# A change to a kernel

A Trainium2 kernel in raw Bass. Each change is traced through the code before it is run; then its result is given, and at the end why.

## The inputs

From the reference program:

~~~python
kernel_name = 'mk_gnn_preln_d4_gnn_r64_111ab1'
~~~

The reference program's inputs, by name, type and shape:

~~~text
x: float32 [100000, 64]
src: int32 [50000]
dst: int32 [50000]
edge_type_16: int32 [50000]
L0_gnn_weight: float32 [16, 64, 64]
L1_gnn_Wl: float32 [3, 64, 64]
L1_gnn_Wr: float32 [3, 64, 64]
L1_gnn_b: float32 [3, 64]
L2_gnn_weight1: float32 [64, 64]
L2_gnn_weight2: float32 [64, 64]
L3_gnn_Wl1: float32 [128, 64]
L3_gnn_bl1: float32 [128]
L3_gnn_Wr1: float32 [128, 64]
L3_gnn_br1: float32 [128]
L3_gnn_att1: float32 [4, 32]
L3_gnn_bias1: float32 [128]
L3_gnn_Wl2: float32 [64, 128]
L3_gnn_bl2: float32 [64]
L3_gnn_Wr2: float32 [64, 128]
L3_gnn_br2: float32 [64]
L3_gnn_att2: float32 [1, 64]
L3_gnn_bias2: float32 [64]
~~~

## The kernel

This version passes the check below. Parts that the changes do not touch are left out, as marked.

~~~python
from contextlib import ExitStack
import numpy as np
import concourse.bass as bass
from concourse import mybir
ALU = mybir.AluOpType
ACT = mybir.ActivationFunctionType
F32 = mybir.dt.float32
F16 = mybir.dt.float16
I32 = mybir.dt.int32
AX_X = mybir.AxisListType.X
P = 128
N = 100000
E = 50000
D = 64
D2 = 2 * D
C = 28
CHUNKS = 14
TURNS = CHUNKS // 2
TILES = C * CHUNKS
ROWS = P * TILES
G4 = 4
GROUPS = C // G4
PC = 14
PCHUNKS = TILES // PC
NP_ = 125
NT = N // NP_
NC = 20
NCHUNKS = NT // NC
NGROUPS = NC // G4
RELS = 16
HEADS = 4
HI = (N >> 8) + 1
LOB = 2
# ... lines 34 to 42 left out
 MISS, SCR, CNT_C) = range(18)
IX_FT, IX_FTG, IX_LASTQ, IX_LAST, IX_OUT, SCR_I, SCR_J, NEG = range(8)
class Chain:
    def __init__(self, eng, sem):
        self.eng, self.sem, self.n = eng, sem, 0
    def reset(self):
        if self.n:
            self.eng.wait_ge(self.sem, 1)
        self.eng.sem_clear(self.sem)
        self.n = 0
    def __call__(self, ins):
        self.n += 1
        ins.then_inc(self.sem, 1)
        self.eng.wait_ge(self.sem, self.n)
def build_program(nc, x, src, dst, etype, w0, wl, wr, wb, w1, w2, gwl1, gbl1, gwr1, gbr1, gatt1, gbias1,
                  gwl2, gbl2, gwr2, gbr2, gatt2, gbias2, out):
    with ExitStack() as ctx:
        def sb(name, shape, dt=F32):
            return ctx.enter_context(nc.sbuf_tensor(name, shape, dt))
        def dram(name, shape, dt=F32):
            return nc.dram_tensor(name, shape, dt, kind="Internal").ap()
        def rows(name, width=D):
            return dram(name, [P, TILES * width])
        def by_row(t, width=D):
            return t.rearrange("p (t f) -> (p t) f", f=width)
        xsrc, xdst = rows("x_of_src"), rows("x_of_dst")
        lone = [rows(f"lone_state{k}") for k in range(4)]
# ... lines 70 to 84 left out
        etf = edges("etf")
        tmp = edges("tmp")
        srci, dsti = edges("srci", I32), edges("dsti", I32)
        srcq, dstq = edges("srcq", I32), edges("dstq", I32)
        EE = sb("EE", [P, 3 * HEADS, TILES])
        Ea, Eb, Ec = EE[:, 0:HEADS, :], EE[:, HEADS:2 * HEADS, :], EE[:, 2 * HEADS:, :]
        G = sb("G", [P, 2, C * D])
        XB = sb("XB", [P, 2, C * D])
        HH = sb("HH", [P, 2, C * D2])
        R = sb("R", [P, 2, C * D2])
        O = sb("O", [P, 2, C * D2])
        PG = sb("PG", [P, 2, PC * D])
        AT = sb("AT", [P, 2, 512])
        SX = sb("SX", [P, 2, 1024])
        XC = sb("XC", [P, C * D])
        SQ = sb("SQ", [P, C * D])
        IW = sb("IW", [P, 2, C], I32)
        st = sb("st", [P, 4, C])
        fw = sb("fw", [P, 2, 6, HCOLS])
# ... lines 104 to 110 stand in the diff
        W0 = sb("W0", [P, RELS // 2, D])
        WD = sb("WD", [P, 3, D])
        WS = sb("WS", [P, 3, D2])
        W12 = sb("W12", [P, D])
        WG1 = sb("WG1", [P, 2 * D2])
        WG2 = sb("WG2", [P, D2])
        BS = sb("BS", [1, 3, D2])
        BG2 = sb("BG2", [1, D2])
        ATTD = sb("ATTD", [P, HEADS])
        bl1b = sb("bl1b", [P, D2])
        lastb = sb("lastb", [P, D])
        blc = sb("blc", [P, 2])
        bsc = sb("bsc", [P, 4])
        attb2 = sb("attb2", [P, D])
        bias1c = sb("bias1c", [P, 1])
        bias2b = sb("bias2b", [P, D])
# ... lines 127 to 132 left out
        PS = ctx.enter_context(nc.psum_tensor("PS", [P, 8, 512], F32))
        def sem(name):
            return ctx.enter_context(nc.semaphore(name))
        bar = sem("phase_ended")
        chv, cha, chp = sem("dve_step"), sem("act_step"), sem("pool_step")
        s_fill, s_const = sem("fills_made"), sem("constants_made")
        s_in, s_w = sem("indices_loaded"), sem("weights_loaded")
        s_line, s_shift = sem("dst_line_stored"), sem("shifted_dst_loaded")
        s_keys = sem("index_columns_made")
        s_cols = sem("partition_columns_made")
        s_trans = sem("setup_products_made")
        s_hot, s_binned, s_bins, s_info = sem("one_hots_made"), sem("one_hots_used"), sem("bins_made"), sem("node_info_stored")
        s_pg, s_pst, s_infog = [sem("x_rows_gathered0"), sem("x_rows_gathered1")], [sem("x_rows_stored0"), sem("x_rows_stored1")], sem("info_gathered")
        s_infoc = sem("info_copied")
        s_xc, s_sq, s_var, s_std = sem("ln_centred"), sem("ln_squared"), sem("ln_variance"), sem("ln_deviation")
        s_ld, s_st = [sem("loaded0"), sem("loaded1")], [sem("stored0"), sem("stored1")]
        s_turned, s_copied = sem("groups_transposed"), sem("transposed_copied")
        s_mult, s_out = sem("groups_multiplied"), sem("products_copied")
        s_ready, s_done = sem("chunk_ready"), sem("chunk_done")
        s_carry = sem("carry_multiplied")
        s_ldg = [sem("defaults_loaded0"), sem("defaults_loaded1")]
        s_g = [sem("gathered0"), sem("gathered1")]
        s_scan = sem("chunk_scanned")
        s_patch, s_patched = sem("patch_rows_gathered"), sem("patch_rows_scattered")
        s_prep, s_lone = sem("prep_step"), sem("lone_xl2_stored")
        s_exp, s_elu = sem("exponentials_made"), sem("elu_made")
        s_sums, s_leaky, s_scored = sem("score_sums_copied"), sem("leaky_made"), sem("groups_scored")
        s_sm = sem("softmax_step")
        s_last = sem("last_tails_known")
        s_scan2 = sem("dst_rows_spread")
        s_tot = [sem("totals_stored0"), sem("totals_stored1")]
        s_left = sem("left_halves_copied")
# ... lines 165 to 180 stand in the diff
            normed = k >= 2
            plan(layer, ldg=TURNS * 16, ld=(1 + normed) * TURNS * 16, st=(1 + normed) * TURNS * 16, tot=TURNS * 16, gath=TURNS * 16 * C,
                 scan=CHUNKS, ready=CHUNKS + 1, group=GROUPS * CHUNKS + 1, done=(CHUNKS + 1) * normed, ln=normed * (CHUNKS + 1), carry=1,
                 patch=(2 + normed) * 16, patched=(1 + normed) * 16)
        plan("att1", ldg=TURNS * 16, ld=TURNS * 16, st=TURNS * 16, gath=TURNS * 16 * C, ready=CHUNKS, group=GROUPS * CHUNKS, patch=16)
        plan("sum1", ld=TURNS * 16, st=TURNS * 16, scan=CHUNKS, ready=CHUNKS + 1, group=GROUPS * CHUNKS + 1, carry=1,
             patch=16, patched=32)
        plan("att2", ldg=TURNS * 16, ld=TURNS * 16, st=TURNS * 16, gath=TURNS * 16 * C, done=CHUNKS, patch=16)
        plan("sum2", ld=2 * TURNS * 16, st=TURNS * 16, scan=CHUNKS, ready=CHUNKS, carry=1, patch=32, patched=16)
        BAR = {name: n for n, name in enumerate(["setup", "bins", "source", "dest", "nodes", "prep"])}
        for name in LAYERS:
# ... lines 192 to 195 left out
        AHEAD = 2
# ... lines 197 to 199 left out
        def over(ap, n):
            return ap.unsqueeze(2).broadcast_to([ap.shape[0], ap.shape[1], n])
        def cut(ap, n=D):
            return ap.rearrange("p (m n) -> p m n", n=n)
        def paired(eng, turns, body, start=0):
            with eng.Fori(start, turns) as it:
                for b in range(2):
                    body(2 * it + b, it, b)
        class Barrier:
            def __init__(self, eng):
                self.eng, self.n = eng, 0
# ... lines 211 to 218 left out
        def _(sp):
# ... lines 220 to 223 left out
            for to, of in ((dsti, dst), (srci, src), (tmp[:].bitcast(I32), etype)):
                sp.dma_start(to[0:FULL, :], of[0:FULL * TILES].rearrange("(p t) -> p t", t=TILES)).then_inc(s_in, 16)
                sp.dma_start(to[FULL:P, 0:REST], of[FULL * TILES:E].rearrange("(p t) -> p t", p=1)).then_inc(s_in, 16)
# ... lines 227 to 256 left out
            def streams(phase, chunks, loads, stores, begin=None):
# ... lines 258 to 269 left out
                def turn(i, it, b):
                    store(i, it, b)
                    load(i + 2, it + 1, b)
# ... lines 273 to 280 left out
            CD = C * D
# ... lines 282 to 297 left out
            def layer_streams(phase, early, late, stores, early_free, finished, c_of=lambda i: i, totals=None):
# ... lines 299 to 312 left out
                def turn(i, it, b):
                    store(i, it, b)
                    load_early(i + 2, it + 1, b)
                    load_late(i + 2, it + 1, b)
# ... lines 317 to 411 left out
        def _(pool):
# ... lines 413 to 433 left out
            for which, (idx, to) in enumerate(((srci, xsrc), (dsti, xdst))):
                def turn(it, b, first):
                    step.reset()
                    if not first:
                        pool.wait_ge(s_pst[b], 16 * (it + which * (PCHUNKS // 2)))
                    step(pool.tensor_copy(IW[:, b, 0:PC], idx[:, bass.ds((2 * it + b) * PC, PC)]))
                    for j in range(PC):
                        gather(PG[:, b, j * D:(j + 1) * D], x, IW[:, b, j:j + 1], N - 1, s_pg[b])
                    pool.wait_ge(s_pg[b], 16 * PC * (it + 1 + which * (PCHUNKS // 2)))
                    pool.wait_ge(chp, 1)
                    pool.dma_start(chunk(to, 2 * it + b, PC * D), PG[:, b, :]).then_inc(s_pst[b], 16)
# ... lines 445 to 468 left out
            def gathers(phase, table_, to):
                def turn(i, it, b):
                    step.reset()
                    pool.wait_ge(s_ldg[b], before[phase, "ldg"] + 16 * (it + 1))
                    c = i if phase in LAYERS else i * (-1) + (CHUNKS - 1)
                    step(pool.tensor_copy(IW[:, b, :], srcq[:, bass.ds(c * C, C)]))
                    for j in range(C):
                        gather(to(b, j), table_, IW[:, b, j:j + 1], ROWS - 1, s_g[b])
# ... lines 477 to 481 left out
            for k, layer in enumerate(LAYERS):
# ... lines 483 to 488 left out
                if normed:
                    gather(XB[:, 0, 0:D], by_row(resid[k - 2]), at_tail, ROWS - 1, s_patch)
                    pool.wait_ge(s_done, before[layer, "done"] + CHUNKS + 1)
                else:
                    pool.wait_ge(s_out, before[layer, "group"] + AHEAD + GROUPS * CHUNKS + 1)
# ... lines 494 to 501 left out
            pool.wait_ge(s_out, before["sum1", "group"] + AHEAD + GROUPS * CHUNKS + 1)
# ... lines 503 to 508 left out
            def output(i, it, b):
                step.reset()
                pool.wait_ge(s_ready, before["sum2", "ready"] + 1 + i)
# ... lines 512 to 522 left out
        def _(dve):
            step = Chain(dve, chv)
            barrier = Barrier(dve)
            cast, tt, ts = dve.tensor_copy, dve.tensor_tensor, dve.tensor_scalar
            def col(k):
                return cols[:, k:k + 1]
            def coli(k):
                return colsi[:, k:k + 1]
            step(dve.memset(zeroh[:], 0.0))
            step(dve.memset(ones[:], 1.0))
            step(dve.memset(epsc[:], EPS))
            step(dve.memset(HH[:], 0.0))
# ... lines 535 to 541 stand in the diff
            acc_f = O[:, 0, 2 * TILES:3 * TILES]
            fields = {}
            for k, (key, q) in enumerate(((srci, srcq), (dsti, dstq))):
                hi_f, lo_f = EE[:, 3 + 2 * k, :], EE[:, 4 + 2 * k, :]
                fields[k] = (hi_f, lo_f)
                step(ts(scr_i, key[:], 8, None, ALU.logical_shift_right))
                step(cast(hi_f, scr_i))
                step(ts(scr_i, key[:], 255, None, ALU.bitwise_and))
                step(cast(lo_f, scr_i))
                step(ts(scr_i, key[:], 127, None, ALU.bitwise_and))
                step(cast(scr_f, scr_i))
                step(dve.scalar_tensor_tensor(out=acc_f, in0=scr_f, scalar=float(LOB * HI), in1=hi_f, op0=ALU.mult, op1=ALU.add))
# ... lines 554 to 633 left out
            with dve.Fori(0, HTURNS) as it:
                for b in range(2):
# ... lines 636 to 639 left out
                    for k in range(HCOLS):
# ... lines 641 to 646 left out
                        last = ts(o[:, 3 * h1 + 256:], iota_h[:, 0:256], sc[3], None, ALU.is_equal)
                    last.then_inc(s_hot, 1)
# ... lines 649 to 657 left out
            def norm(x_in, h_out, n, ln, parts=P):
                xc, sq = cut(XC[0:parts, 0:n * D]), cut(SQ[0:parts, 0:n * D])
                mean, var, dev, inv = (st[0:parts, k, 0:n] for k in range(4))
                step(dve.tensor_reduce(mean, cut(x_in), AX_X, ALU.add))
                step(ts(mean, mean, 1.0 / D, None, ALU.mult))
                tt(xc, cut(x_in), over(mean, D), ALU.subtract).then_inc(s_xc, 1)
                dve.wait_ge(s_sq, ln)
                dve.tensor_reduce(var, sq, AX_X, ALU.add).then_inc(s_var, 1)
                dve.wait_ge(s_std, ln)
                step(dve.reciprocal(inv, dev))
                return dve.scalar_tensor_tensor(out=cut(h_out), in0=xc, scalar=0.0, in1=over(inv, D), op0=ALU.max, op1=ALU.mult)
            def scans(out_, in_, flags, initial, width, n=C, backward=False):
                order = slice(None, None, -1) if backward else slice(None)
                for f in range(width):
                    last = dve.tensor_tensor_scan(out=out_[:, order, f], data0=flags[:, order], data1=in_[:, order, f],
                                                  initial=initial[:, f:f + 1], op0=ALU.mult, op1=ALU.add)
                return last
            CD = C * D
# ... lines 676 to 700 stand in the diff
            barrier()
            def dest(i, it, b):
                step.reset()
                dve.wait_ge(s_ld[b], before["dest", "ld"] + 32 * (it + 1))
                step(tt(cut(SQ[:]), VB[:].unsqueeze(1).broadcast_to([P, C, D]), over(first_tail[:, bass.ds(i * C, C)], D), ALU.mult))
                step(tt(XB[:, b, :], XB[:, b, :], R[:, b, 0:CD], ALU.add))
                step(tt(XB[:, b, :], XB[:, b, :], SQ[:], ALU.add))
                norm(XB[:, b, :], G[:, b, :], C, before["dest", "ln"] + 1 + i).then_inc(s_done, 1)
# ... lines 709 to 723 stand in the diff
            step(ts(tmp[:], EE[:, 0, :], 0.0, FAR, ALU.is_equal, ALU.mult))
            step(ts(EE[:, 0, :], EE[:, 0, :], 1.0, None, ALU.subtract))
            step(tt(tmp[:], tmp[:], EE[:, 0, :], ALU.add))
            step(cast(srcq[:], tmp[:]))
            step(cast(EE[:, 2, :], dsti[:]))
            step(tt(EE[:, 2, :], EE[:, 2, :], tail[:], ALU.mult))
            step(dve.scalar_tensor_tensor(out=EE[:, 2, :], in0=rest[:], scalar=FAR, in1=EE[:, 2, :], op0=ALU.mult, op1=ALU.add))
            step(cast(dstq[:], EE[:, 2, :]))
            step(ts(EE[:, 1, :], EE[:, 1, :], 1.0, None, ALU.max))
            ts(EE[:, 5, :], EE[:, 5, :], 1.0, None, ALU.max).then_inc(s_prep, 1)
            dve.wait_ge(s_patch, 16)
            step(ts(cols[:, SCR:SCR + 1], PG[:, 0, 0:1], 1.0, 0.0, ALU.subtract, ALU.max))
            cast(coli(IX_LAST), cols[:, SCR:SCR + 1]).then_inc(s_last, 1)
# ... lines 737 to 743 left out
            tt(col(SCR), col(SCR), bias1c[:], ALU.max).then_inc(s_prep, 1)
            dve.wait_ge(s_carry, before["prep", "carry"] + 1)
# ... lines 746 to 760 left out
            def new_state(k, layer, i, b, n):
                o, xb = O[:, b, 0:n * D], XB[:, b, 0:n * D]
# ... lines 763 to 767 left out
                norm(xb, o, n, before[layer, "ln"] + 1 + i).then_inc(s_done, 1)
            for b in range(2):
                dve.sem_inc(s_tot[b], 16)
            for k, layer in enumerate(LAYERS):
                normed = k >= 2
                def gathered(i, it, b):
# ... lines 774 to 779 left out
                    scans(cut(R[:, b, 0:CD]), cut(G[:, b, :]), same[:, bass.ds(i * C, C)], R[:, 1 - b, CD - D:CD], D).then_inc(s_scan, 1)
# ... lines 781 to 788 left out
                if normed:
                    gathered(0, 0, 0)
                    state(0, 0, 0)
                    def turn(i, it, b, next_it):
                        gathered(i + 1, next_it, 1 - b)
                        finish(i, it, b)
                        state(i + 1, next_it, 1 - b)
# ... lines 796 to 800 left out
                else:
                    def turn(i, it, b):
                        gathered(i, it, b)
                        state(i, it, b)
# ... lines 805 to 852 left out
            def back(i):
# ... lines 854 to 856 left out
            def spread(phase, i, it, b, to, initial):
                dve.wait_ge(s_ld[b], before[phase, "ld"] + 16 * (it + 1))
                at = bass.ds(back(i) * C, C)
                step(tt(cut(XB[:, b, :]), cut(XB[:, b, :]), over(tail[:, at], D), ALU.mult))
                step(cast(st[:, 0, :], rest[:, at]))
                return scans(to, cut(XB[:, b, :]), st[:, 0, :], initial, D, backward=True)
# ... lines 863 to 948 left out
            def weighted2(i, it, b):
                step.reset()
                dve.wait_ge(s_ld[b], before["sum2", "ld"] + 32 * (it + 1))
                at = bass.ds(i * C, C)
                step(tt(cut(G[:, b, :]), cut(G[:, b, :]), over(Eb[:, 0, at], D), ALU.mult))
                scans(cut(R[:, b, 0:CD]), cut(G[:, b, :]), same[:, at], R[:, 1 - b, CD - D:CD], D).then_inc(s_scan, 1)
                dve.wait_ge(s_scan, before["sum2", "scan"] + 1 + i)
                result(R[:, b, 0:CD], O[:, b, 0:CD], XB[:, b, :], C, over(Ec[:, 0, at], D)).then_inc(s_ready, 1)
# ... lines 957 to 960 left out
            dve.wait_ge(s_carry, before["sum2", "carry"] + 1)
            step(tt(R[:, 0, 0:D], R[:, 0, 0:D], PS[:, 3, 0:D], ALU.add))
            result(R[:, 0, 0:D], O[:, 0, 0:D], XB[:, 0, 0:D], 1, over(tz[:, 5, 0:1], D)).then_inc(s_sm, 1)
            barrier()
        @block.tensor
        def _(pe):
# ... lines 967 to 970 left out
            pe.matmul(PS[:, 0, 0:P], cols[:, DF:DF + 1].broadcast_to([P, P]), ident[:], start=True, stop=True).then_inc(s_trans, 1)
            pe.wait_ge(s_w, 16 * WEIGHT_LOADS)
            pe.transpose(PS[:, 1, 0:P], SQ[:, 0:D2], ident[:]).then_inc(s_trans, 1)
            pe.transpose(PS[:, 1, P:2 * P], SQ[:, D2:2 * D2], ident[:]).then_inc(s_trans, 1)
# ... lines 975 to 985 left out
            with pe.Fori(0, HTURNS) as it:
                for b in range(2):
                    hot = Rh[:, b, 0:HCOLS * HSLOT].rearrange("p (k s) -> p k s", k=HCOLS)
                    pe.wait_ge(s_hot, 2 * it + b + 1)
                    for k in range(HCOLS):
                        o = hot[:, k, :]
                        for l in range(LOB):
                            lo_src = o[:, 3 * h1 + l * P:3 * h1 + (l + 1) * P]
                            lo_dst = o[:, 3 * h1 + 256 + l * P:3 * h1 + 256 + (l + 1) * P]
                            pe.matmul(PS[:, l, 0:h1], lo_src, o[:, 0:h1], start=False, stop=False, skip_group_check=True)
                            pe.matmul(PS[:, LOB + l, 0:h1], lo_dst, o[:, h1:2 * h1], start=False, stop=False, skip_group_check=True)
                            last = pe.matmul(PS[:, 2 * LOB + l, 0:h1], lo_dst, o[:, 2 * h1:3 * h1], start=False, stop=False, skip_group_check=True)
                    last.then_inc(s_binned, 1)
            for k in range(3 * LOB):
# ... lines 1000 to 1074 stand in the diff
            pe.matmul(PS[:, 3, 0:D], cols[:, SCR:SCR + 1].broadcast_to([P, P]), WG2[:, 0:D], start=True, stop=False)
            pe.matmul(PS[:, 3, 0:D], ones[:], BG2[:, 0:D], start=False, stop=True).then_inc(s_carry, 1)
            barrier()
            def turn(phase, i, b, g, n=G4, freed=None):
                pe.wait_ge(s_ready, before[phase, "ready"] + 1 + i)
                if 2 <= g < GROUPS:
                    pe.wait_ge(*(freed(i, g - 2) if freed else (s_copied, before[phase, "group"] + GROUPS * i + g - 1)))
                k = (g + b * GROUPS) % 2
                for q in range(n):
                    last = pe.transpose(PS[:, 4 + k, q * P:(q + 1) * P], HH[:, b, (g * G4 + q) * D2:(g * G4 + q + 1) * D2], ident[:])
                last.then_inc(s_turned, 1)
            def multiply(phase, i, b, g, weights, bias, width, n=G4, to_bank=None, ready=None):
                k = (g + b * GROUPS) % 2
                at = before[phase, "group"] + GROUPS * i + g
                if ready is None:
                    pe.wait_ge(s_copied, before[phase, "group"] + GROUPS * i + g + 1)
                else:
                    pe.wait_ge(*ready(i, g))
                pe.wait_ge(s_out, at + 1)
                for q in range(n):
                    if width == 2 * D2:
                        to = PS[:, 2 * k + q // 2, (q % 2) * width:(q % 2 + 1) * width]
                    else:
                        to = PS[:, 6 + k, q * width:(q + 1) * width]
                    last = pe.matmul(to, AT[:, k, q * P:(q + 1) * P], weights, start=True, stop=bias is None, skip_group_check=True)
                    if bias is not None:
                        last = pe.matmul(to, ones[:], bias, start=False, stop=True, skip_group_check=True)
                last.then_inc(s_mult, 1)
# ... lines 1103 to 1110 left out
            def carry(phase, width, at):
                pe.matmul(PS[:, 3, 0:width], CARRY[:], R[:, 1, at - width:at], start=True, stop=True).then_inc(s_carry, 1)
# ... lines 1113 to 1120 left out
            def sums1(i, b, g):
                k = (g + b * GROUPS) % 2
                at = before["att1", "group"] + GROUPS * i + g
                pe.wait_ge(s_copied, at + 1)
                pe.wait_ge(s_out, at + 1)
                pe.matmul(PS[:, k, :], WG1[:, 0:D2], AT[:, k, :], start=True, stop=True, skip_group_check=True)
                for q in range(G4):
                    last = pe.matmul(PS[:, 6 + k, q * P:(q + 1) * P], AT[:, k, q * P:(q + 1) * P], WG1[:, D2:], start=True, stop=True,
                                     skip_group_check=True)
                last.then_inc(s_mult, 1)
            def scored1(i, b, g):
                k = (g + b * GROUPS) % 2
                pe.wait_ge(s_leaky, GROUPS * i + g + 1)
                for q in range(G4):
                    at = (g * G4 + q) * HEADS
                    last = pe.matmul(PS[:, 2 + b, at:at + HEADS], SX[:, k, q * P:(q + 1) * P], ATTD[:], start=True, stop=True,
                                     skip_group_check=True)
                last.then_inc(s_scored, 1)
# ... lines 1139 to 1149 left out
            def softmax(heads, at):
                pe.wait_ge(s_sm, at + 1)
                for k in range(2):
                    last = pe.transpose(PS[0:heads, 0, k * P:(k + 1) * P], tz[:, k, 0:heads], ident[:])
                last.then_inc(s_sm, 1)
                pe.wait_ge(s_sm, at + 3)
                for k in range(2):
                    last = pe.transpose(PS[:, 1, k * HEADS:k * HEADS + heads], rowz[0:heads, 4 + k, :], ident[0:heads, 0:heads])
                last.then_inc(s_sm, 1)
# ... lines 1159 to 1163 left out
            ready = lambda i, g: (s_elu, GROUPS * i + g + 1 + AHEAD)
# ... lines 1165 to 1169 left out
            barrier()
            barrier()
            softmax(1, 8)
            barrier()
            barrier()
            carry("sum2", D, C * D)
            barrier()
        @block.scalar
        def _(act):
            barrier = Barrier(act)
            act.wait_ge(s_keys, 3)
# ... lines 1181 to 1250 stand in the diff
            act.activation(rs_dst[:], EE[:, 5, :], ACT.Sqrt)
            act.wait_ge(s_last, 1)
            act.activation(cols[:, SCR:SCR + 1], bias1c[:], ACT.Exp).then_inc(s_prep, 1)
            barrier()
            def copy(phase, i, b, g, n=G4):
                k = (g + b * GROUPS) % 2
                at = before[phase, "group"] + GROUPS * i + g
                act.wait_ge(s_turned, at + 1)
                act.wait_ge(s_mult, at + 1)
                act.copy(AT[:, k, 0:n * P], PS[:, 4 + k, 0:n * P]).then_inc(s_copied, 1)
            def multiplied(phase, i, g):
                act.wait_ge(s_mult, before[phase, "group"] + GROUPS * i + g + 1 + AHEAD)
            def out_rows(func):
                def put(phase, i, b, g, n=G4):
                    k = (g + b * GROUPS) % 2
                    multiplied(phase, i, g)
                    act.activation(O[:, b, g * 256:g * 256 + n * D], PS[:, 6 + k, 0:n * D], func).then_inc(s_out, 1)
# ... lines 1268 to 1288 left out
            def score_sums(phase, i, b, g):
# ... lines 1290 to 1293 left out
                act.activation(SX[:, k, 0:512], PS[:, k, :], ACT.Identity, bias=blc[:, 0:1]).then_inc(s_sums, 1)
            put_scores = products("att1", copy, score_sums)
            def scores1(i, it, b):
                act.wait_ge(s_g[b], before["att1", "gath"] + 16 * C * (it + 1))
                act.copy(cut(HH[:, b, :], D2)[:, :, 0:D], cut(G[:, b, :])).then_inc(s_left, 1)
# ... lines 1299 to 1341 left out
def kernel(**inputs):
# ... lines 1343 to 1345 left out
    arrays, args = {}, []
    for name in _INS:
        a = np.ascontiguousarray(inputs[name])
        arrays[f"in_{name}"] = a
        args.append(nc.dram_tensor(f"in_{name}", a.shape, mybir.dt.from_np(a.dtype), kind="ExternalInput").ap())
# ... lines 1351 to 1353 left out
~~~

## The check

Each version is built for the chip and then run in the instruction-level simulator with its race detector on. The run must end, and the outputs must be finite and agree with the reference within bounds. A version can fail by a data race, a semaphore race, a deadlock, NaN or inf, wrong values, a read of memory that it has not written, or a refusal by the build. The simulator fills memory that was never written with NaN and refuses most reads of bytes that still belong to an earlier tile.

## Change 1, to the kernel above

~~~diff
--- before.py
+++ after.py
@@ -104,7 +104,7 @@
         info = XC[:, 0:LOB * HI * 2].rearrange("p (l h c) -> p l h c", l=LOB, c=2)
         ident = sb("ident", [P, P])
         iota_h = sb("iota_h", [P, HI + 1], F16)
-        iota_r = sb("iota_r", [P, RELS])
+        relc = sb("relc", [P, RELS // 2])
         ones = sb("ones", [1, P])
         zeroh = sb("zeroh", [P, 512], F16)
         epsc = sb("epsc", [P, 1])
@@ -165,16 +165,32 @@
         s_rows = [sem("second_operands_stored0"), sem("second_operands_stored1")]
         SM_STEPS = 17
         s_sc = [sem("output_rows_scattered0"), sem("output_rows_scattered1")]
-        s_mask, s_mturned = sem("masked_rows_made"), sem("masked_rows_transposed")
-        s_mcopied, s_mmult, s_mout = sem("masked_copied"), sem("messages_multiplied"), sem("messages_copied")
+        s_turnedh = sem("turned_rows_copied")
+        s_spread, s_mask = sem("rows_and_types_turned"), sem("masks_made")
+        s_mmult, s_mout = sem("messages_multiplied"), sem("messages_copied")
+        s_lmade, s_lput = sem("lone_units_made"), sem("lone_units_copied")
+        def lone_units(groups, backs):
+            stages = [("turn", 0, 0)] + [("step", k, k + 1) for k in range(3)] + [("back", k, k + 2) for k in backs]
+            return [(stage, k, v - lag) for v in range(groups + 4) for stage, k, lag in stages if 0 <= v - lag < groups]
+        def made_from(unit):
+            stage, k, g = unit
+            return {"step": ("step", k - 1, g) if k else ("turn", 0, g), "back": ("step", k, g)}[stage]
+        SRC_UNITS, NODE_UNITS = lone_units(GROUPS, range(3)), lone_units(NGROUPS, [2])
+        SRC_RING, NODE_RING = 2, 5
+        CREDIT = 5
+        PAIRS = C // 2
+        SRC_AT = [O[:, k, C * D:C * D + 1024] for k in range(2)]
+        NODE_AT = [SX[:, k, :] for k in range(2)]
+        MASKED = [SX[:].rearrange("p b n -> p (b n)"), EE[:, 6:, :].rearrange("p k t -> p (k t)")[:, 0:2048]]
+        TY = [tmp[:, b * C:(b + 1) * C] for b in range(2)]
         counts, before = {}, {}
         def plan(phase, **adds):
             for name, n in adds.items():
                 before[phase, name] = counts.get(name, 0)
                 counts[name] = counts.get(name, 0) + n
-        plan("source", ld=TURNS * 16, st=5 * TURNS * 16, ln=2 * CHUNKS, group=3 * GROUPS * CHUNKS, ready=CHUNKS, done=CHUNKS, carry=1)
+        plan("source", ld=TURNS * 16, st=5 * TURNS * 16, ln=2 * CHUNKS, lone=len(SRC_UNITS) * CHUNKS, ready=CHUNKS, done=CHUNKS, carry=1)
         plan("dest", ld=2 * TURNS * 16, st=2 * TURNS * 16, ln=CHUNKS, done=CHUNKS)
-        plan("nodes", ld=NCHUNKS // 2 * 16, st=NCHUNKS // 2 * 16, ln=NCHUNKS, group=3 * NGROUPS * NCHUNKS, ready=NCHUNKS, done=NCHUNKS)
+        plan("nodes", ld=NCHUNKS // 2 * 16, st=NCHUNKS // 2 * 16, ln=NCHUNKS, lone=len(NODE_UNITS) * NCHUNKS, ready=NCHUNKS, done=NCHUNKS)
         plan("prep", patch=16, carry=1)
         LAYERS = [f"layer{k}" for k in range(4)]
         for k, layer in enumerate(LAYERS):
@@ -535,7 +551,9 @@
             step(dve.memset(R[:], 0.0))
             dve.wait_ge(s_const, 5)
             step(cast(iota_h[:], XC[:, 0:HI + 1].bitcast(I32)))
-            step(cast(iota_r[:], XC[:, 0:RELS].bitcast(I32)))
+            step(cast(relc[:], XC[:, 0:RELS // 2].bitcast(I32)))
+            step(ts(relc[0:D], relc[0:D], 2.0, None, ALU.mult))
+            step(ts(relc[D:P], relc[D:P], 2.0, 1.0, ALU.mult, ALU.add))
             dve.wait_ge(s_in, 16 * 6)
             step(cast(etf[:], tmp[:].bitcast(I32)))
             scr_i, scr_f = O[:, 0, 0:TILES].bitcast(I32), O[:, 0, TILES:2 * TILES]
@@ -676,25 +694,38 @@
             def wait_done(phase, i):
                 dve.wait_ge(s_done, before[phase, "done"] + 1 + i)
                 step(dve.memset(cols[:, SCR:SCR + 1], 0.0))
-            def source(i, it, b):
-                step.reset()
+            def source_first(i, it, b):
                 dve.wait_ge(s_ld[b], before["source", "ld"] + 16 * (it + 1))
-                ln = before["source", "ln"] + 1 + 2 * i
+                step(cast(TY[b], etf[:, bass.ds(i * C, C)]))
+                ln = before["source", "ln"] + (1 if isinstance(i, int) and i == 0 else 2 * i)
                 norm(XB[:, b, :], G[:, b, :], C, ln).then_inc(s_ready, 1)
                 dve.wait_ge(s_ready, before["source", "ready"] + 1 + i)
-                which = cut(SQ[:, 0:C * RELS], RELS)
-                step(tt(which, over(etf[:, bass.ds(i * C, C)], RELS), iota_r[:].unsqueeze(1).broadcast_to([P, C, RELS]), ALU.is_equal))
-                for j in range(C):
-                    dve.wait_ge(s_mturned, 2 * (i * C + j) + 2)
-                    tt(cut(O[:, j % 2, CD:CD + RELS * D]), G[:, b, j * D:(j + 1) * D].unsqueeze(1).broadcast_to([P, RELS, D]),
-                       over(which[:, j, :], D), ALU.mult).then_inc(s_mask, 1)
-                dve.wait_ge(s_out, before["source", "group"] + AHEAD + 3 * GROUPS * (i + 1))
+                step(dve.memset(col(SCR), 0.0))
+            def source(i, it, b, next_it=None):
+                step.reset()
+                for q in range(PAIRS):
+                    dve.wait_ge(s_turnedh, i * PAIRS + q + 1)
+                    dve.wait_ge(s_mmult, i * PAIRS + q + 1)
+                    for r in range(RELS // 2):
+                        last = dve.scalar_tensor_tensor(out=MASKED[q % 2][:, r * 256:(r + 1) * 256], in0=PS[:, q % 2, 256:512],
+                                                        scalar=relc[:, r:r + 1], in1=AT[:, q % 2, 0:256], op0=ALU.is_equal, op1=ALU.mult)
+                    last.then_inc(s_mask, 1)
+                if next_it is not None:
+                    source_first(i + 1, next_it, 1 - b)
+                dve.wait_ge(s_lput, before["source", "lone"] + CREDIT + len(SRC_UNITS) * (i + 1))
                 step(tt(XB[:, b, :], XB[:, b, :], O[:, b, 0:CD], ALU.add))
-                step(norm(XB[:, b, :], O[:, b, 0:CD], C, ln + 1))
+                ln = before["source", "ln"] + (2 * i + 3 if next_it is not None else 2 * i + 2)
+                step(norm(XB[:, b, :], O[:, b, 0:CD], C, ln))
                 dve.wait_ge(s_mout, AHEAD + GROUPS * (i + 1))
                 scans(cut(R[:, b, CD:]), cut(R[:, b, 0:CD]), same[:, bass.ds(i * C, C)], R[:, 1 - b, 2 * CD - D:2 * CD], D).then_inc(s_done, 1)
                 wait_done("source", i)
-            paired(dve, TURNS, source)
+            dve.sem_inc(s_mask, AHEAD)
+            source_first(0, 0, 0)
+            with dve.Fori(0, TURNS - 1) as it:
+                source(2 * it, it, 0, it)
+                source(2 * it + 1, it, 1, it + 1)
+            source(CHUNKS - 2, TURNS - 1, 0, TURNS - 1)
+            source(CHUNKS - 1, TURNS - 1, 1)
             step.reset()
             dve.wait_ge(s_carry, 1)
             step(cast(VB[:], PS[:, 5, 0:D]))
@@ -709,15 +740,24 @@
                 wait_done("dest", i)
             paired(dve, TURNS, dest)
             barrier()
-            def nodes(i, it, b):
-                step.reset()
+            def nodes_first(i, it, b):
                 dve.wait_ge(s_ld[b], before["nodes", "ld"] + 16 * (it + 1))
+                step(dve.memset(col(SCR), 0.0))
+                norm(XB[0:NP_, b, 0:NC * D], G[0:NP_, b, 0:NC * D], NC, before["nodes", "ln"] + 1 + i, NP_).then_inc(s_ready, 1)
+            def nodes_last(i, it, b):
+                dve.wait_ge(s_lput, before["nodes", "lone"] + CREDIT + len(NODE_UNITS) * (i + 1))
                 xb = XB[0:NP_, b, 0:NC * D]
-                norm(xb, G[0:NP_, b, 0:NC * D], NC, before["nodes", "ln"] + 1 + i, NP_).then_inc(s_ready, 1)
-                step(tt(cut(xb), cut(xb), bias2b[0:NP_].unsqueeze(1).broadcast_to([NP_, NC, D]), ALU.add))
-                dve.wait_ge(s_out, before["nodes", "group"] + AHEAD + 3 * NGROUPS * (i + 1))
                 tt(xb, xb, O[0:NP_, b, 0:NC * D], ALU.add).then_inc(s_done, 1)
-            paired(dve, NCHUNKS // 2, nodes)
+                wait_done("nodes", i)
+            nodes_first(0, 0, 0)
+            with dve.Fori(0, NCHUNKS // 2 - 1) as it:
+                for b in range(2):
+                    step.reset()
+                    nodes_first(2 * it + b + 1, it + b, 1 - b)
+                    nodes_last(2 * it + b, it, b)
+            nodes_first(NCHUNKS - 1, NCHUNKS // 2 - 1, 1)
+            for b in range(2):
+                nodes_last(NCHUNKS - 2 + b, NCHUNKS // 2 - 1, b)
             step.reset()
             barrier()
             dve.wait_ge(s_infoc, 1)
@@ -1000,75 +1040,68 @@
                 last = pe.matmul(PS[:, k, 0:HI + 1], zeroh[:, 0:P], zeroh[:, 0:HI + 1], start=False, stop=True, skip_group_check=True)
             last.then_inc(s_binned, 1)
             barrier()
-            class Lone:
-                def __init__(self, phase, groups, parts):
-                    self.phase, self.groups, self.parts = phase, groups, parts
-                def turn(self, i, b, u):
-                    s, g = divmod(u, self.groups)
-                    if s == 0:
-                        pe.wait_ge(s_ready, before[self.phase, "ready"] + 1 + i)
+            def lone_unit(phase, units, ring, first_bank, arrays, parts, i, b, n):
+                unit = stage, k, g = units[n]
+                base = before[phase, "lone"] + len(units) * i
+                width = 2 * parts
+                bank = first_bank + (n + b * len(units)) % ring
+                at = arrays[(g + b * (len(units) % 2)) % 2]
+                pe.wait_ge(s_lput, base + n + 1 - ring + CREDIT)
+                if stage == "turn":
+                    pe.wait_ge(s_ready, before[phase, "ready"] + 1 + i)
+                    for q in range(2):
+                        last = pe.transpose(PS[:, bank, q * parts:(q + 1) * parts],
+                                            G[0:parts, b, (2 * g + q) * D2:(2 * g + q + 1) * D2], ident[0:parts, 0:parts])
+                else:
+                    pe.wait_ge(s_lput, base + units.index(made_from(unit)) + 1 + CREDIT)
+                    if stage == "step":
+                        last = pe.matmul(PS[:, bank, 0:width], WS[:, k, :], at[:, k * 256:k * 256 + width], start=True, stop=True,
+                                         skip_group_check=True)
                     else:
-                        pe.wait_ge(s_out, before[self.phase, "group"] + AHEAD + 1 + 3 * self.groups * i + u - self.groups)
-                    of = (G[:, b, :], HH[:, b, 0:C * D], HH[:, b, C * D:])[s]
-                    k = (u + b * 3 * self.groups) % 2
-                    for q in range(2):
-                        last = pe.transpose(PS[:, 4 + k, q * P:q * P + self.parts],
-                                            of[0:self.parts, (2 * g + q) * D2:(2 * g + q + 1) * D2], ident[0:self.parts, 0:self.parts])
-                    last.then_inc(s_turned, 1)
-                def multiply(self, i, b, u):
-                    s = u // self.groups
-                    k = (u + b * 3 * self.groups) % 2
-                    n = before[self.phase, "group"] + 3 * self.groups * i + u
-                    pe.wait_ge(s_copied, n + 1)
-                    pe.wait_ge(s_out, n + 1)
-                    for q in range(2):
-                        to = PS[0:self.parts, 6 + k, q * P:(q + 1) * P]
-                        pe.matmul(to, AT[:, k, q * P:q * P + self.parts], WS[:, s, :], start=True, stop=False, skip_group_check=True)
-                        last = pe.matmul(to, ones[:, 0:self.parts], BS[:, s, :], start=False, stop=True, skip_group_check=True)
-                    last.then_inc(s_mult, 1)
+                        for q in range(2):
+                            last = pe.transpose(PS[0:parts, bank, q * P:(q + 1) * P],
+                                                at[:, (k + 1) * 256 + q * parts:(k + 1) * 256 + (q + 1) * parts], ident[:])
+                last.then_inc(s_lmade, 1)
             pe.sem_inc(s_mult, AHEAD)
-            pe.sem_inc(s_mturned, 2 * AHEAD)
             pe.sem_inc(s_mmult, AHEAD)
-            lone_steps = Lone("source", GROUPS, P)
-            def mask_turn(i, j):
-                pe.wait_ge(s_mask, i * C + j + 1)
-                for h in range(2):
-                    pe.wait_ge(s_mcopied, 2 * (i * C + j) + h + 1)
-                    for r in range(RELS // 4):
-                        at = C * D + (h * RELS // 4 + r) * D2
-                        last = pe.transpose(PS[:, h, r * P:(r + 1) * P], O[:, j % 2, at:at + D2], ident[:])
-                    last.then_inc(s_mturned, 1)
-            def mask_multiply(i, b, j):
-                pe.wait_ge(s_mcopied, 2 * (i * C + j) + 2 + AHEAD)
-                if j % G4 == 0:
-                    pe.wait_ge(s_mout, i * GROUPS + j // G4 + 1)
-                to = PS[:, 2 + (j // G4 + b) % 2, (j % G4) * D:(j % G4 + 1) * D]
-                for r in range(RELS // 2):
-                    last = pe.matmul(to, SX[:, j % 2, r * P:(r + 1) * P], W0[:, r, :], start=(r == 0), stop=(r == RELS // 2 - 1),
-                                     skip_group_check=True)
+            def spread(i, b, q):
+                pe.wait_ge(s_ready, before["source", "ready"] + 1 + i)
+                pe.wait_ge(s_mask, i * PAIRS + q + 1)
+                for j in range(2):
+                    at = 2 * q + j
+                    pe.matmul(PS[:, q % 2, j * P:(j + 1) * P], G[:, b, at * D:(at + 1) * D].unsqueeze(1).broadcast_to([P, 2, D]), ident[:],
+                              start=True, stop=True, skip_group_check=True)
+                    last = pe.matmul(PS[:, q % 2, 256 + j * P:256 + (j + 1) * P], TY[b][:, at:at + 1].broadcast_to([P, P]), ident[:],
+                                     start=True, stop=True, skip_group_check=True)
+                last.then_inc(s_spread, 1)
+            def message(i, b, q):
+                pe.wait_ge(s_mask, i * PAIRS + q + 1 + AHEAD)
+                g = q // 2
+                if q % 2 == 0:
+                    pe.wait_ge(s_mout, i * GROUPS + g + 1)
+                for j in range(2):
+                    to = PS[:, 2 + (g + b) % 2, (2 * (q % 2) + j) * D:(2 * (q % 2) + j + 1) * D]
+                    for r in range(RELS // 2):
+                        last = pe.matmul(to, MASKED[q % 2][:, r * 256 + j * P:r * 256 + (j + 1) * P], W0[:, r, :], start=(r == 0),
+                                         stop=(r == RELS // 2 - 1), skip_group_check=True)
                 last.then_inc(s_mmult, 1)
             def source(i, it, b):
-                for u in range(C + 1):
-                    if u < 3 * GROUPS:
-                        lone_steps.turn(i, b, u)
-                    if u < C:
-                        mask_turn(i, u)
-                    if 1 <= u <= 3 * GROUPS:
-                        lone_steps.multiply(i, b, u - 1)
-                    if u >= 1:
-                        mask_multiply(i, b, u - 1)
+                for q in range(2):
+                    spread(i, b, q)
+                for n in range(len(SRC_UNITS)):
+                    lone_unit("source", SRC_UNITS, SRC_RING, 6, SRC_AT, P, i, b, n)
+                for q in range(PAIRS):
+                    message(i, b, q)
+                    if q + 2 < PAIRS:
+                        spread(i, b, q + 2)
             paired(pe, TURNS, source)
             pe.wait_ge(s_done, before["source", "done"] + CHUNKS)
             pe.matmul(PS[:, 5, 0:D], CARRY[:], R[:, 1, 2 * C * D - D:2 * C * D], start=True, stop=True).then_inc(s_carry, 1)
             barrier()
             barrier()
-            node_steps = Lone("nodes", NGROUPS, NP_)
             def nodes(i, it, b):
-                for u in range(3 * NGROUPS + 1):
-                    if u < 3 * NGROUPS:
-                        node_steps.turn(i, b, u)
-                    if u >= 1:
-                        node_steps.multiply(i, b, u - 1)
+                for n in range(len(NODE_UNITS)):
+                    lone_unit("nodes", NODE_UNITS, NODE_RING, 0, NODE_AT, NP_, i, b, n)
             paired(pe, NCHUNKS // 2, nodes)
             barrier()
             pe.wait_ge(s_prep, 3)
@@ -1181,70 +1214,74 @@
             act.activation(rs_in[:], inv_in[:], ACT.Sqrt).then_inc(s_trans, 1)
             barrier()
             barrier()
-            def norm(n, ln, parts=P):
+            def square(n, ln, parts=P):
                 act.wait_ge(s_xc, ln)
                 act.activation(SQ[0:parts, 0:n * D], XC[0:parts, 0:n * D], ACT.Square).then_inc(s_sq, 1)
+            def root(n, ln, parts=P):
                 act.wait_ge(s_var, ln)
                 act.activation(st[0:parts, 2, 0:n], st[0:parts, 1, 0:n], ACT.Sqrt, bias=epsc[0:parts, :], scale=1.0 / D).then_inc(s_std, 1)
-            class Lone:
-                def __init__(self, phase, groups, parts):
-                    self.phase, self.groups, self.parts = phase, groups, parts
-                def n(self, i, u):
-                    return before[self.phase, "group"] + 3 * self.groups * i + u
-                def turned(self, i, b, u):
-                    k = (u + b * 3 * self.groups) % 2
-                    act.wait_ge(s_turned, self.n(i, u) + 1)
-                    act.wait_ge(s_mult, self.n(i, u) + 1)
-                    if self.parts == P:
-                        act.copy(AT[:, k, 0:2 * P], PS[:, 4 + k, 0:256]).then_inc(s_copied, 1)
-                    else:
-                        act.copy(cut(AT[:, k, 0:2 * P], P)[:, :, 0:self.parts], cut(PS[:, 4 + k, 0:256], P)[:, :, 0:self.parts]
-                                 ).then_inc(s_copied, 1)
-                def out(self, i, b, u):
-                    s, g = divmod(u, self.groups)
-                    k = (u + b * 3 * self.groups) % 2
-                    act.wait_ge(s_mult, self.n(i, u) + 1 + AHEAD)
-                    to = (HH[:, b, 0:C * D], HH[:, b, C * D:], O[:, b, 0:C * D])[s]
-                    act.activation(to[0:self.parts, g * 256:(g + 1) * 256], PS[0:self.parts, 6 + k, 0:256],
-                                   ACT.Relu if s < 2 else ACT.Identity).then_inc(s_out, 1)
+            def norm(n, ln):
+                square(n, ln)
+                root(n, ln)
+            def lone_unit(phase, units, ring, first_bank, arrays, parts, rows_to, i, b, n, last_bias=2):
+                stage, k, g = units[n]
+                width = 2 * parts
+                bank = first_bank + (n + b * len(units)) % ring
+                at = arrays[(g + b * (len(units) % 2)) % 2]
+                act.wait_ge(s_lmade, before[phase, "lone"] + len(units) * i + n + 1)
+                if stage == "turn":
+                    last = act.copy(at[:, 0:width], PS[:, bank, 0:width])
+                elif stage == "step":
+                    last = act.activation(at[:, (k + 1) * 256:(k + 1) * 256 + width], PS[:, bank, 0:width],
+                                          ACT.Relu if k < 2 else ACT.Identity, bias=bsc[:, k:k + 1] if k < 2 else bsc[:, last_bias:last_bias + 1])
+                else:
+                    last = act.copy(rows_to(k)[0:parts, g * 256:(g + 1) * 256], PS[0:parts, bank, 0:256])
+                last.then_inc(s_lput, 1)
             act.sem_inc(s_out, AHEAD)
             act.sem_inc(s_mout, AHEAD)
-            act.sem_inc(s_mcopied, AHEAD)
-            lone_steps = Lone("source", GROUPS, P)
-            def mask_copy(i, j):
-                act.wait_ge(s_mmult, i * C + j + 1)
-                for h in range(2):
-                    act.wait_ge(s_mturned, 2 * (i * C + j) + h + 1 + 2 * AHEAD)
-                    act.copy(SX[:, j % 2, h * 512:(h + 1) * 512], PS[:, h, :]).then_inc(s_mcopied, 1)
+            act.sem_inc(s_lput, CREDIT)
+            def turned(i, q):
+                act.wait_ge(s_spread, i * PAIRS + q + 1)
+                act.wait_ge(s_mask, i * PAIRS + q + 1)
+                act.copy(AT[:, q % 2, 0:256], PS[:, q % 2, 0:256]).then_inc(s_turnedh, 1)
             def messages(i, b, g):
-                act.wait_ge(s_mmult, i * C + (g + 1) * G4 + AHEAD)
+                act.wait_ge(s_mmult, i * PAIRS + 2 * g + 2 + AHEAD)
                 act.copy(R[:, b, g * 256:(g + 1) * 256], PS[:, 2 + (g + b) % 2, 0:256]).then_inc(s_mout, 1)
-            def source(i, it, b):
-                ln = before["source", "ln"] + 1 + 2 * i
-                norm(C, ln)
-                for u in range(C + 1):
-                    if u < 3 * GROUPS:
-                        lone_steps.turned(i, b, u)
-                    if u < C:
-                        mask_copy(i, u)
-                    if 1 <= u <= 3 * GROUPS:
-                        lone_steps.out(i, b, u - 1)
-                    if u >= G4 and u % G4 == 0:
-                        messages(i, b, u // G4 - 1)
-                norm(C, ln + 1)
-            paired(act, TURNS, source)
+            def source(i, it, b, more=True):
+                rows_to = lambda k: (HH[:, b, 0:C * D], HH[:, b, C * D:], O[:, b, 0:C * D])[k]
+                for q in range(2):
+                    turned(i, q)
+                for n in range(len(SRC_UNITS)):
+                    lone_unit("source", SRC_UNITS, SRC_RING, 6, SRC_AT, P, rows_to, i, b, n)
+                for q in range(PAIRS):
+                    if q + 2 < PAIRS:
+                        turned(i, q + 2)
+                    if q % 2:
+                        messages(i, b, q // 2)
+                ln = before["source", "ln"] + 2 * i
+                if more:
+                    norm(C, ln + 2)
+                norm(C, ln + 2 + more)
+            norm(C, before["source", "ln"] + 1)
+            paired(act, TURNS - 1, source)
+            source(CHUNKS - 2, None, 0)
+            source(CHUNKS - 1, None, 1, more=False)
             barrier()
             paired(act, TURNS, lambda i, it, b: norm(C, before["dest", "ln"] + 1 + i))
             barrier()
-            node_steps = Lone("nodes", NGROUPS, NP_)
-            def nodes(i, it, b):
-                norm(NC, before["nodes", "ln"] + 1 + i, NP_)
-                for u in range(3 * NGROUPS + 1):
-                    if u < 3 * NGROUPS:
-                        node_steps.turned(i, b, u)
-                    if u >= 1:
-                        node_steps.out(i, b, u - 1)
-            paired(act, NCHUNKS // 2, nodes)
+            def nodes(i, it, b, more=True):
+                ln = before["nodes", "ln"] + 2 + i
+                for n in range(len(NODE_UNITS)):
+                    if more and n == 4:
+                        square(NC, ln, NP_)
+                    if more and n == 10:
+                        root(NC, ln, NP_)
+                    lone_unit("nodes", NODE_UNITS, NODE_RING, 0, NODE_AT, NP_, lambda k: O[:, b, 0:NC * D], i, b, n, last_bias=3)
+            square(NC, before["nodes", "ln"] + 1, NP_)
+            root(NC, before["nodes", "ln"] + 1, NP_)
+            paired(act, NCHUNKS // 2 - 1, nodes)
+            nodes(NCHUNKS - 2, None, 0)
+            nodes(NCHUNKS - 1, None, 1, more=False)
             barrier()
             act.wait_ge(s_prep, 1)
             act.activation(rs_src[:], EE[:, 1, :], ACT.Sqrt)
~~~

### Trace

1. The diff, in order.
   - Names: `iota_r` becomes `relc` [P, 8]. Semaphores `s_turnedh`, `s_spread`, `s_lmade`, `s_lput` arrive, and `s_mturned`, `s_mcopied` go. The unit tables, `CREDIT` = 5, `SRC_AT`, `NODE_AT`, `MASKED` and `TY` are aliases over O, SX, EE rows 6+ and tmp. The plans swap `group` for `lone`.
   - DVE setup fills `relc`. DVE source and nodes are software-pipelined, with the first norm of i+1 inside chunk i.
   - PE gets `lone_unit`, `spread` and `message`. ACT gets the matching copies, a split norm and peeled last chunks.

2. Unit tables. Source: 7 groups × (1 turn + 3 steps + 3 backs) = 49. Nodes: N/125 = 800 tiles, 40 chunks, 5 groups, 5 × 5 = 25 units. `range(groups + 4)` reaches lag 4 of the last group. `made_from` of step k sits one v earlier, and that of back k also one v earlier, so no unit waits on a later one.

3. Rings. Source bank = 6 + (n + 49b) % 2: chunk 0 ends on 6, chunk 1 starts on 7, and two chunks make 98, even. Nodes: 25 is a multiple of 5, banks 0..4. PE waits `base + n + 1 - ring + CREDIT`: source n=0 wants 4 against 5 present; n=2 wants 6, which is unit 0 copied. Nodes start with 686 + 5 = 691 and n=0 wants 687; n=5 wants 692, unit 0 copied. The bank being written is never one that ACT still reads.

4. Can an `at` slot be overwritten before its reader is done? Slot k+1 of group g is read by step k+1 and back k at v = g+k+2. Its next writer is step k of g+2 at v = g+k+3. ACT waits for `s_lmade` of that later unit, and the Trainium skill's tensor engine page says matmuls complete in program order, so the readers are over. Group parity across chunks: 7 and 5 are both odd, so `b * (len(units) % 2)` continues the alternation. Closed. Sizes: O slots end at 1792 + 1024 = 2816 of 3584; the SX slots are 1024 wide.

5. Arithmetic of the chain. `WS[:, k, :]` as stationary with x transposed gives the transpose of x@WS, and the bias is then per partition: `bsc[:, k:k+1]`. Relu stands for k<2 as before. The nodes use column 3, and the separate `bias2b` add is gone. The producer of `bsc` (four columns, already declared) is in left-out lines, so nothing printed contradicts it. Widths 250 with parts 125: turn writes q·125, step carries 250 columns, back slices q·125 and transposes to 125 partitions. Consistent.

6. Masks. `spread` computes G transposed, repeated on both 64-partition halves, into bank q%2 columns 0:256, and the types into 256:512. The stationary operand is 128 elements with a zero step, one more dim than the older `broadcast_to([P, P])`; the Trainium skill allows element steps in later dims. `relc` is 2r below partition 64 and 2r+1 above, matching W0's pair layout. Each `MASKED` block r holds 256 columns, 8 × 256 = 2048; EE rows 6..11 offer 6 × 392 = 2352. `scalar_tensor_tensor` has one PSUM input and a legal per-partition scalar.
   Types are small integers, exact through identity.

7. Mask semaphores, `s_mask` starting at 2, PAIRS = 14. PE `spread` q waits q+1: q=0 passes, q=2 wants 3, mask 0 made. ACT `turned` waits for `s_spread` and the same `s_mask`, so AT[q%2] is free. DVE waits for `s_turnedh`, so ACT and DVE never read the bank together. DVE also waits `s_mmult` q+1 with 2 credited, so MASKED[q%2] is free. `message` waits q+3, mask q itself. Messages: ACT wants 2g+4, both pairs of g; PE wants `s_mout` g+1, group g-2 copied; bank parity continues since 7 is odd. Chunk 13 q=13: indices 195, same relations. Does `start` of the second j in one bank harm the first? The first is complete, and only bits are cleared. Closed.

8. Norm counters in source. DVE: first(0)=1, first(1)=2, second(0)=3, first(2)=4, second(1)=5, ..., first(13)=26, second(12)=27, second(13)=28. ACT: 1, then ln+2, ln+3 with ln=2i: 2,3; 4,5; at i=12: 26,27; at i=13 with `more=False`: 28. Equal, and the total is 28 = 2·CHUNKS.
   Nodes: DVE 1+i; ACT primes 1, then 2+i through i=38, giving 40. Equal.

9. Load indices. `source(2it, it, 0, it)` prefetches 2it+1 with turn `it`; the odd half prefetches 2it+2 with `it+1`; the peeled chunk prefetches 13 with turn 6. Nodes: (2it+b+1, it+b, 1-b), 19 turns, then 39 with turn 19, b=1. All match.

10. Deadlock question. DVE in chunk i waits for load i+1, issued after `store(i-1)`, and done(i-1) is already posted. ACT reaches norm i+1 after the messages, which need only masks that DVE has finished before `source_first`. PE waits ready(i+1) afterwards. In nodes ACT stops at n=4 for `s_xc` of i+1; DVE gets there once nodes_last(i-1) is over, which needs only chunk i-1's copies. No cycle.

11. Early overwrite of buffer 1-b. G, TY and HH of i-1 were read by PE units finished before done(i-1); stores of i-1 are ordered through the load of i+1 (the `streams` body is left out, and the former code also wrote G right after that load). O[b] of chunk i is written after ready(i), issued after chunk i-2's `wait_done`. XC between two norms: the added `memset(col(SCR))` step completes after the prior norm's last instruction; the DVE queue is in order and its wait follows. Source waits for `s_ready` itself.

12. Removed counts. `group` now starts at 0 for layers; `s_turned`, `s_copied` and `s_out`/`s_mult` are no longer raised by source or nodes, while the AHEAD credits remain. Former totals 294 and 600 were even, and layers compute parity from g and b only. `Chain` continues across prologues with the static count equal to the sem value. The net growth in semaphores is two.

13. Forecast: all traced counts meet. The riskiest new access is the prefetching norm's write of G[:, 1-b] and TY during chunk i, closed by the load wait and `wait_done`. Residual doubt lies in unseen `bsc` contents, the life of EE rows 6+ and tmp, and the repeated stationary pattern. A pass is expected.

Verdict before the run: it passes the check (chance of passing: 82 in 100).

### Result

The version was refused by the build.

~~~text
AssertionError: matmul: the stationary operand (lhsT) lowers to [[3584, 128], [0, 2], [1, 64]], which must be a [K, M] pattern with exactly one free dimension (got 3 dims including the partition dim); slice or rearrange lhsT so its free dims merge (the compiler back end: "RHS AP can only have one free dimension")
  line 1097, in _: paired(pe, TURNS, source)
  line 223, in paired: body(2 * it + b, it, b)
  line 1090, in source: spread(i, b, q)
  line 1072, in spread: pe.matmul(PS[:, q % 2, j * P:(j + 1) * P], G[:, b, at * D:(at + 1) * D].unsqueeze(1).broadcast_to([P, 2, D]), ident[:],
~~~

## Trying a fix

Step 6 of the trace admitted the repeated stationary operand, and this is the fault. The message refuses lhsT in `spread`, called from line 1090: `[[3584, 128], [0, 2], [1, 64]]` is 128 partitions with row step 3584 (2 * C * D), then a repeat of 2 with step 0, then the D = 64 columns of one tile. A step of 0 followed by a step of 1 cannot merge into the single free dimension that the build wants. The change's `.unsqueeze(1).broadcast_to([P, 2, D])` set it off. A repair must still put G transposed on both 64-partition halves of the bank, with a plain stationary operand. Two matmuls do so, one into partitions 0:D and one into D:P, without new storage or a new semaphore. The `TY[b]` operand next to it has only the dimension `[0, 128]`, as the older `cols` product has, and the stationary slices of `MASKED` and `WS` each have one free dimension; they need no edit.

~~~diff
--- before.py
+++ after.py
@@ -1070,6 +1070,7 @@
                 for j in range(2):
                     at = 2 * q + j
-                    pe.matmul(PS[:, q % 2, j * P:(j + 1) * P], G[:, b, at * D:(at + 1) * D].unsqueeze(1).broadcast_to([P, 2, D]), ident[:],
-                              start=True, stop=True, skip_group_check=True)
+                    for h in range(2):
+                        pe.matmul(PS[h * D:(h + 1) * D, q % 2, j * P:(j + 1) * P], G[:, b, at * D:(at + 1) * D], ident[:],
+                                  start=True, stop=True, skip_group_check=True)
                     last = pe.matmul(PS[:, q % 2, 256 + j * P:256 + (j + 1) * P], TY[b][:, at:at + 1].broadcast_to([P, P]), ident[:],
                                      start=True, stop=True, skip_group_check=True)
~~~

Each stationary operand is now 64 contiguous columns, so the build should accept it. The outputs start at partitions 0 and 64, both legal column tiles, and every product is complete by itself, so clearing written-bits in its quadrants harms nothing. `s_spread` still rises once, after the last matmul of the pair, so no count moves. The remaining risk is a second fault that the refusal hid: the unseen filling of `bsc`, or the life of the aliased EE rows and tmp. Chance of passing: 77 in 100.

The patched version passed the check.

The run confirms that the build accepts both 64-column products and that the values and the order hold in the simulator; the patched version was not run on a chip. The patch cures the fault for the check. It gives up no overlap that the change set out and adds no wait, at the price of one more matmul per tile. The doubts about `bsc` and the aliased EE rows and tmp, guesses at left-out lines, brought no failure.

## Why change 1 failed

The deciding rule is the build's own, quoted in its message: a stationary operand must be a [K, M] pattern "with exactly one free dimension". Before the change, the printed stationary operands were plain slices or one repeated column, such as `cols[:, DF:DF + 1].broadcast_to([P, P])`, so each kept to one free dimension. No printed line repeated a run of several elements there.

On a chip. The build refuses this version, so no program exists and nothing reaches a chip.

The trace in hindsight. Step 6 went wrong. It saw the operand and described it as "one more dim than the older `broadcast_to([P, P])`", then closed with "the Trainium skill allows element steps in later dims". What the skill's SBUF page gives is how later dimensions step within a partition, for operands in general. It does not promise every operand slot the same number of dimensions, and the stationary slot is narrower. Step 13 listed the "repeated stationary pattern" only as residual doubt, with no test. Step 11 holds a smaller slip: it counts HH among what the PE units read. In the changed source phase the PE units read G, `TY`, `MASKED` and the `at` slots, besides weights and `ident`, while ACT writes HH through `rows_to`. The slip plays no part in the refusal.

The printed code was enough to work out the pattern: `unsqueeze(1)` followed by `broadcast_to([P, 2, D])` leaves steps 0 and 1 with counts 2 and 64. A comparison with the earlier kernel's printed stationary operands marks the new form as untested, though the rule itself has to be known.

The counts recounted in steps 2, 3, 7, 8 and 12 agree with the code. The patched version passed with all of them unchanged, so the check found no second fault behind the refusal.

To carry over. When a change puts a broadcast or reshaped view into a matmul's stationary operand, write out its [step, count] pairs and check that the free dimensions merge into one. A zero-step repeat of a single column passes this test, while a repeat of a longer run does not.
